# A change to a kernel

A Trainium2 kernel in raw Bass. Each change is traced through the code before it is run; then its result is given, and at the end why.

## The inputs

From the reference program:

~~~python
kernel_name = 'mk_gps_d1_gnn_r32_6d92fe'
~~~

The reference program's inputs, by name, type and shape:

~~~text
x: float32 [625, 1024]
src: int32 [10000]
dst: int32 [10000]
L0_gnn_W: float32 [4, 1024, 256]
L0_gnn_a_l: float32 [4, 256]
L0_gnn_a_r: float32 [4, 256]
L0_mix_w_qkv: float32 [1024, 3072]
L0_mix_w_o: float32 [1024, 1024]
L0_ffn_weight: float32 [1024, 1024]
L0_ffn_bias: float32 [1024]
~~~

## The kernel

This version passes the check below. Parts that the changes do not touch are left out, as marked.

~~~python
import concourse.bass as bass
from concourse import mybir
# ... lines 3 to 9 stand in the diff
    N, D = x.shape
    P = 125
    NT = N // P
    KT = D // 128
    HEADS, F = 4, 256
    CH = 512
    DK, PAIR = 64, 128
    NPAIR = D // PAIR
    HP = NPAIR // 2
    E = edges.shape[1]
    ET = E // P
    SEG = ET // NT
    QUAD = 4
    HALF = (N + 1) // 2 + 1
    NPAD = 2 * ((N + 1) // 2)
    BASE = 4096
    GROUP_SEGS = [(0, 1), (2, 3), (4,)]
    NG = len(GROUP_SEGS)
    assert max(len(g) for g in GROUP_SEGS) * SEG * P < BASE and NT * P == N and ET * P == E
    MAGIC = 12582912.0
# ... lines 30 to 32 left out
    Z_CH, KV_CH, Q_CH = 2, 4, 2
    RQ = (Z_CH + KV_CH) * KT
    UPS = 2 * NT
    NU = D // CH * KT
    ctx = ExitStack()
    with ctx:
# ... lines 39 to 45 stand in the diff
        def sb(name, shape, dtype=f32):
            return ctx.enter_context(nc.sbuf_tensor(name, shape, dtype))
        x_sb = at("x_sb", [P, NT, D], f32, 0)
        act_hi = at("act_hi", [128, KT, N], f32r, 20480)
        act_lo = at("act_lo", [128, KT, N], f32r, 40480)
        z_hi = at("z_hi", [P, NT, D], f32r, AREA)
# ... lines 52 to 59 stand in the diff
        dst_f = at("dst_f", [P, ET], f32, AREA + 57984)
        src_half = at("src_half", [P, ET], f32, AREA + 58304)
        src_worth = at("src_worth", [P, ET], f32, AREA + 58624)
        wo_hi = at("wo_hi", [128, KT, D], f32r, AREA)
        wo_lo = at("wo_lo", [128, KT, D], f32r, AREA + 32768)
# ... lines 65 to 76 stand in the diff
        exp_a = at("exp_a", [P, N], f32, GAT + 5024)
        exp_b = at("exp_b", [P, N], f32, GAT + 7552)
        prob = at("prob", [P, 2, N], f32, GAT + 10080)
        pt_hi = at("pt_hi", [P, NT, P], f32r, GAT + 15104)
# ... lines 81 to 96 stand in the diff
        bn = sb("bn", [P, 2, 6])
        mv = sb("mv", [P, NT, 2])
        ln = sb("ln", [P, NT, 9])
        elr = sb("elr", [P, NT, 2 * HEADS])
# ... lines 101 to 106 left out
        abs_sum = sb("abs_sum", [128, NU + 1])
        scales = sb("scales", [128, 8])
        ps = ctx.enter_context(nc.psum_tensor("ps", [128, 8, 512], f32))
        pt_ps = ps[:, 5:7, :].rearrange("p b (c q) -> p (b c) q", q=128)
        AGG = 7
# ... lines 112 to 117 stand in the diff
        consts = sem("consts")
        kv_zero = sem("kv_zero")
        idx = sem("idx")
        oh_ready, oh_used = sem("oh_ready"), sem("oh_used")
# ... lines 122 to 129 stand in the diff
        proj_done = sem("proj_done")
        z_hi_ready, z_used = sem("z_hi_ready"), sem("z_used")
        el = sem("el")
        el_ps, el_free = sem("el_ps"), sem("el_free")
# ... lines 134 to 137 left out
        agg_done, agg_free = sem("agg_done"), sem("agg_free")
        rs = sem("rs")
        kq_copy, kq_min, kq_exp, kq_ready = sem("kq_copy"), sem("kq_min"), sem("kq_exp"), sem("kq_ready")
        ones_v, kv_done, kv_free = sem("ones_v"), sem("kv_done"), sem("kv_free")
        qt_done, qt_free = sem("qt_done"), sem("qt_free")
        f_abs, fscale, fs_ps = sem("f_abs"), sem("fscale"), sem("fs_ps")
# ... lines 144 to 156 stand in the diff
        def unit(u):
            return u // NT, u % NT
        def stream_q(i):
            return RQ + i if i < QUAD else RQ + QUAD + 2 * (i - QUAD) + 1
        def stream_o(i):
            return RQ + QUAD + 2 * i if i < NU - QUAD else RQ + NU + i
        NSTREAM = RQ + 2 * NU
        EARLY = RQ + QUAD
        block = ctx.enter_context(nc.Block())
        @block.sync
        def _(sp):
            sp.dma_start(edge_i[:], edges.rearrange("a (p t) -> p a t", p=P)).then_inc(edges_in, 16)
            for t in range(NT):
                sp.dma_start(x_sb[:, t, :], x[t * P:(t + 1) * P, :]).then_inc(x_in[t], 16)
                if t < QUAD:
                    sp.dma_start(w_raw[:, t, :], weights[t]).then_inc(raw_in[t], 16)
            sp.dma_start(alr[:], bass.AP(a_lr.tensor, 0, [[0, P], [1, 2 * D]])).then_inc(alr_in, 16)
            def load_quad(q):
                for s in range(QUAD):
# ... lines 176 to 207 stand in the diff
                    sp.dma_start(out[t * P:(t + 1) * P, c * CH:(c + 1) * CH],
                                 x_sb[:, t, c * CH:(c + 1) * CH]).then_inc(stored, 16)
            sp.wait_ge(stored, 16 * 2 * NT)
        @block.gpsimd
        def _(pool):
# ... lines 213 to 215 left out
            pool.memset(ones[:], 1.0).then_inc(consts, 1)
            pool.memset(ident[:], 0.0).then_inc(consts, 1)
            pool.wait_ge(consts, 4)
# ... lines 219 to 229 stand in the diff
                                   w_hi[:, i % QUAD, :].bitcast(f32), ALU.subtract).then_inc(w_ready, 1)
            def lo_o(i):
                c, k = i // KT, i % KT
                pool.wait_ge(w_hi_ready, stream_o(i) + 1)
                pool.tensor_tensor(wo_lo[:, k, c * CH:(c + 1) * CH], w_raw[:, stream_o(i) % QUAD, :],
                                   wo_hi[:, k, c * CH:(c + 1) * CH].bitcast(f32),
                                   ALU.subtract).then_inc(w_ready, 1)
            for i in range(NU):
                lo_o(i)
                if i + QUAD < NU:
# ... lines 240 to 272 stand in the diff
                if k < KT - 1:
                    act.wait_ge(w_used, ci * (KT - 1) + (k + 1))
                else:
# ... lines 276 to 298 stand in the diff
                act.wait_ge(pr, un * 2 + 1)
                act.activation(exp_a[:], score[:, b, :], ACT.Exp, bias=sm[:, u, 2:3]).then_inc(exps, 1)
# ... lines 301 to 309 stand in the diff
                            act.activation(el_rows[:, a, :].rearrange("p (c q) -> p c q", q=P),
                                           pt_ps[:P, 0:NT, :P], ACT.Copy).then_inc(el_free, 1)
                        exps_of(0, j * UPS)
                    if g in UNIT_STEPS:
                        u = UNIT_STEPS.index(g)
                        act.wait_ge(pt_done, j * UPS + (u + 1))
                        act.wait_ge(agg_done, j * UPS + (u + 1))
# ... lines 317 to 372 stand in the diff
                    act.activation(act_hi[:, 4 * b:4 * b + 4, t * P:(t + 1) * P],
                                   ps[:, 4 + b, :].rearrange("p (c q) -> p c q", q=128)[:, :, :P],
                                   ACT.Copy).then_inc(attn_hi, 1)
# ... lines 376 to 381 stand in the diff
                c = ln[:, t, :]
                dve.reciprocal(c[:, 2:3], c[:, 1:2]).then_inc(signal, 1)
                dve.wait_ge(signal, n + 1)
                dve.tensor_tensor(c[:, 3:4], c[:, 2:3], c[:, 2:3], ALU.mult).then_inc(signal, 1)
                dve.wait_ge(signal, n + 2)
                dve.tensor_tensor(c[:, 4:5], c[:, 3:4], c[:, 0:1], ALU.mult).then_inc(signal, 1)
                dve.wait_ge(signal, n + 3)
                dve.tensor_scalar(c[:, 5:6], c[:, 4:5], -0.5, 1.5, ALU.mult, ALU.add).then_inc(signal, 1)
                dve.wait_ge(signal, n + 4)
                dve.tensor_tensor(c[:, 6:7], c[:, 5:6], c[:, 2:3], ALU.mult).then_inc(signal, 1)
                dve.wait_ge(signal, n + 5)
# ... lines 393 to 396 left out
            dve.wait_ge(idx, 3)
            dve.tensor_copy(src_half[:], half_i[:, 0, :]).then_inc(idx, 1)
# ... lines 399 to 442 stand in the diff
                pk, un, cs = packed[:, g, :, :], unpack[:], csum[:]
                dve.tensor_scalar(un, pk, -BASE / 2.0 + 48.0, 1.0 / BASE, ALU.add, ALU.mult).then_inc(up, 1)
# ... lines 445 to 473 left out
            with dve.Fori(0, Z_CH) as c:
                for nt in range(NT):
                    for a in range(2):
                        for side in range(2):
# ... lines 478 to 480 left out
                            dve.scalar_tensor_tensor(
                                out=junk[:], in0=tmp[:, nt, a * F:(a + 1) * F], scalar=1.0,
                                in1=alr[:, side, ds(c * CH + a * F, F)], op0=ALU.mult, op1=ALU.mult,
                                accum_out=elr[:, nt, ds(c * 2 + (side * HEADS + a), 1)]).then_inc(el, 1)
                    dve.wait_ge(el, (c * NT + nt) * ELS + (ELS + 1))
                    dve.wait_ge(z_hi_ready, c * NT + (nt + 1))
# ... lines 487 to 503 stand in the diff
                er = sm[:, u, 5:6]
                s0 = un * 6
                dve.tensor_scalar(er, elr[:, dt, ds(j * 2 + (HEADS + a), 1)], 0.0, None, ALU.add).then_inc(st, 1)
# ... lines 507 to 544 left out
            with dve.Fori(0, 2) as j:
# ... lines 546 to 564 left out
                for b in range(2):
                    dve.wait_ge(kv_done, j * 2 + (b + 2))
                    dve.wait_ge(kv_zero, 1)
                    for h in range(2):
                        rws = slice(h * DK, (h + 1) * DK)
                        src = ps[rws, 5 + b, :2 * (PAIR + 1)].rearrange("p (r f) -> p r f", f=PAIR + 1)
# ... lines 571 to 595 stand in the diff
                    dve.wait_ge(num_done, 3 * t + b + 1)
                    src = ps[:P, 5 + b, :n * (PAIR + 2)].rearrange("p (r f) -> p r f", f=PAIR + 2)
                    dve.tensor_scalar(den[:, t % 2, 6 * b:6 * b + 2 * n].rearrange("p (r h) -> p r h", h=2),
                                      src[:, :, PAIR:PAIR + 2], DEN_EPS, None, ALU.add).then_inc(at_v, 1)
# ... lines 600 to 617 left out
            def second_ln(t):
# ... lines 619 to 624 left out
                for h in range(2):
                    dve.bn_stats(bn[:, h, :], x_sb[:, t, h * CH:(h + 1) * CH]).then_inc(x1, 1)
                dve.wait_ge(x1, n + 4)
                dve.bn_aggr(mv[:, t, :], bn[:].rearrange("p a b -> p (a b)")).then_inc(x1, 1)
# ... lines 629 to 636 stand in the diff
            dve.wait_ge(kq_ready, 5 * NT)
            attention(0)
            attn_split(0)
            for t in range(NT):
# ... lines 641 to 648 stand in the diff
            dve.wait_ge(gm_ps, 1)
            dve.reduce_max(gmax[:], ps[0:1, 4, :P], axis=AX.X).then_inc(gm, 1)
            dve.wait_ge(gm_ps, 2)
            dve.tensor_scalar(scales[:P, 3:4], ps[:P, 5, 0:1], 1.0 / 127.0, None, ALU.mult).then_inc(gm, 1)
            dve.wait_ge(gm, 3)
            dve.reciprocal(scales[:P, 4:5], scales[:P, 3:4]).then_inc(quant, 1)
            dve.scalar_tensor_tensor(scales[:P, 5:6], scales[:P, 3:4], -1.0, scales[:P, 0:1],
                                     ALU.mult, ALU.mult).then_inc(quant, 1)
            dve.wait_ge(quant, 2)
# ... lines 658 to 677 stand in the diff
                    dve.wait_ge(ffn_done, 2 * t + c + 1)
                    dve.scalar_tensor_tensor(x_sb[:, t, c * CH:(c + 1) * CH], ps[:P, 2 * (t % 2) + c, :],
# ... lines 680 to 690 stand in the diff
            def three_pass(dst, a, b, first, last):
                pe.matmul(dst, a[0], b[0], start=first, stop=False)
                pe.matmul(dst, a[0], b[1], start=False, stop=False)
                return pe.matmul(dst, a[1], b[0], start=False, stop=last)
            def row_transposes(n):
# ... lines 696 to 707 stand in the diff
                    if g > 0:
# ... lines 709 to 728 stand in the diff
                for nt in range(NT):
                    if k == 0:
                        pe.wait_ge(bank_free, (ci + NG - 1) * NT + (nt + 1))
                    rws = slice(nt * P, (nt + 1) * P)
                    last = three_pass(ps[:P, nt, :], (act_hi[:, k, rws], act_lo[:, k, rws]),
                                      (w_hi[:, slot, :], w_lo[:, slot, :]), k == 0, k == KT - 1)
                    if k == KT - 1:
                        last.then_inc(proj_done, 1)
                if k < KT - 1:
                    last.then_inc(w_used, 1)
# ... lines 739 to 744 stand in the diff
            pe.sem_inc(kv_free, 1)
            with pe.Fori(0, 2) as j:
                for g in range(2 * KT):
                    u = UNIT_STEPS.index(g) if g in UNIT_STEPS else None
                    if u is not None:
# ... lines 750 to 752 left out
                        for s in range(NT):
                            last = pe.transpose(pt_ps[:P, s, :P], prob[:, u % 2, s * P:(s + 1) * P], ident[:P, :P])
# ... lines 755 to 777 left out
                for b in range(2):
                    for r in range(2):
                        pr_ = 2 * b + r
                        for nt in range(NT):
                            last = pe.matmul(ps[:, 5 + b, r * (PAIR + 1):(r + 1) * (PAIR + 1)],
# ... lines 783 to 806 stand in the diff
                    last = pe.matmul(ps[:P, 5 + b, i * (PAIR + 2):(i + 1) * (PAIR + 2)],
                                     q_t[:, r, t * P:(t + 1) * P], kv_blocks[:, r, :], start=True, stop=True)
                    if i == 2 or r == NPAIR - 1:
                        last.then_inc(num_done, 1)
            def attn_transposes(t):
                for b in range(2):
                    pe.wait_ge(attn_ready, 6 * (t + 1))
                    for c in range(4):
                        last = pe.transpose(ps[:, 4 + b, c * 128:c * 128 + P],
# ... lines 816 to 822 stand in the diff
                if t + 1 < NT:
                    pe.wait_ge(attn_lo, 2 * (t + 1))
# ... lines 825 to 866 left out
    rows, cols = w.shape
# ... lines 868 to 875 left out
    first = 4
# ... lines 877 to 904 left out
~~~

## The check

Each version is built for the chip and then run in the instruction-level simulator with its race detector on. The run must end, and the outputs must be finite and agree with the reference within bounds. A version can fail by a data race, a semaphore race, a deadlock, NaN or inf, wrong values, a read of memory that it has not written, or a refusal by the build. The simulator fills memory that was never written with NaN and refuses most reads of bytes that still belong to an earlier tile.

## Change 1, to the kernel above

~~~diff
--- before.py
+++ after.py
@@ -3,7 +3,7 @@
 from contextlib import ExitStack
 def gps_layer(nc, x, edges, a_lr, weights, ffn_weights, bias, out):
     f32, f32r, bf16 = mybir.dt.float32, mybir.dt.float32r, mybir.dt.bfloat16
-    f16, i16, i32 = mybir.dt.float16, mybir.dt.int16, mybir.dt.int32
+    f16, i16, i32, fp8 = mybir.dt.float16, mybir.dt.int16, mybir.dt.int32, mybir.dt.float8e4
     ALU, ACT = mybir.AluOpType, mybir.ActivationFunctionType
     AX = mybir.AxisListType
     ds = bass.ds
@@ -39,7 +39,8 @@
         base = (nc.sbuf_base + 31) // 32 * 32
         AREA = 60480
         RAW, WHI, WLO = 126016, 134208, 142400
-        KVO, CNT, MSK, ELB, GAT, TMP, END = 150592, 154752, 161024, 167296, 177312, 197472, 207712
+        KVO, CNT, MSK, ELB, GAT = 150592, 154752, 161024, 167296, 172320
+        PHI, TERN, TMP, FRAW, IOTA, END = 174752, 184992, 193184, 203424, 207520, 208800
         ctx.enter_context(nc.sbuf_tensor("arena", [128, END], mybir.dt.uint8))
         def at(name, shape, dtype, offset):
             return nc.alloc_sbuf_tensor_at(name, shape, dtype, offset=base + offset)
@@ -52,8 +53,10 @@
         z_lo = at("z_lo", [P, NT, D], f32r, AREA + 20480)
         k_sb = at("k_sb", [P, NT, CH], f32, AREA + 40960)
         v_sb = at("v_sb", [P, NT, HP, PAIR + 1], f32, AREA + 51200)
-        onehot_dst = at("onehot_dst", [P, QUAD, NPAD], bf16, AREA + 40960)
-        onehot_src = at("onehot_src", [P, QUAD, HALF], bf16, AREA + 45984)
+        onehot_dst = at("onehot_dst", [P, SEG, NPAD], bf16, AREA)
+        onehot_src = at("onehot_src", [P, SEG, HALF], bf16, AREA + 20032)
+        csum = at("csum", [P, NT, HALF], f32, AREA + 32768)
+        row_t_sb = at("row_t_sb", [128, 2, 4, P], f32, AREA + 40960)
         alr = at("alr", [P, 2, D], f32, AREA + 48512)
         edge_i = at("edge_i", [P, 2, ET], i32, AREA + 56704)
         half_i = at("half_i", [P, 2, ET], i32, AREA + 57344)
@@ -65,12 +68,11 @@
         w_raw = at("w_raw", [128, QUAD, CH], f32, RAW)
         w_hi = at("w_hi", [128, QUAD, CH], f32r, WHI)
         w_lo = at("w_lo", [128, QUAD, CH], f32r, WLO)
-        tern = at("tern", [128, KT, D], bf16, WHI)
+        tern = at("tern", [128, KT, D], fp8, TERN)
         kv_blocks = at("kv_blocks", [128, NPAIR, PAIR + 2], f32, KVO)
         counts = at("counts", [P, NT, NPAD], i16, CNT)
         no_edge = at("no_edge", [P, NT, NPAD], bf16, MSK)
         el_rows = at("el_rows", [P, 2, N], f32, ELB)
-        csum = at("csum", [P, NT, HALF], f32, ELB)
         q_t = at("q_t", [128, NPAIR, N], f32, CNT)
         packed = at("packed", [P, NG, NT, HALF], f32, GAT)
         score = at("score", [P, 2, N], f32, GAT)
@@ -81,16 +83,16 @@
         pt_lo = at("pt_lo", [P, NT, P], f32r, GAT + 17632)
         diag = at("diag", [P, 2, NT, P], f32, GAT + 10080)
         junk = at("junk", [P, F], f32, GAT)
-        mags = at("mags", [P, D], f32, RAW)
-        phi_q = at("phi_q", [P, NT, CH], f32, GAT)
-        f_raw = at("f_raw", [128, 2, CH], f32, GAT + 10240)
-        above = at("above", [128, 2, CH], bf16, GAT + 14336)
-        bias_sb = at("bias_sb", [P, D], f32, GAT)
-        quant_t = at("quant_t", [128, 2, KT, 128], bf16, GAT + 4096)
+        centred = at("centred", [P, NT, D], f32, RAW)
+        phi_q = at("phi_q", [P, NT, CH], f32, PHI)
+        f_raw = at("f_raw", [128, 2, CH], f32, FRAW)
+        above = at("above", [128, 2, CH], fp8, IOTA)
+        bias_sb = at("bias_sb", [P, D], f32, PHI)
+        quant_t = at("quant_t", [128, 2, KT, 128], bf16, PHI + 4096)
         tmp = at("tmp", [P, NT, CH], f32, TMP)
         unpack = at("unpack", [P, NT, HALF], f32, TMP)
         rows = at("rows", [P, 2, D], f32, TMP)
-        iota = sb("iota", [P, NPAD], f16)
+        iota = at("iota", [P, NPAD], f16, IOTA)
         ident = sb("ident", [128, 128])
         ones = sb("ones", [128, 128])
         zeros = sb("zeros", [P, P], f16)
@@ -112,6 +114,7 @@
         def sem(name):
             return ctx.enter_context(nc.semaphore(name))
         edges_in, alr_in, bias_in = sem("edges_in"), sem("alr_in"), sem("bias_in")
+        row_t_in = sem("row_t_in")
         x_in = [sem(f"x_in{t}") for t in range(NT)]
         raw_in = [sem(f"raw_in{s}") for s in range(QUAD)]
         f_in = [sem(f"f_in{s}") for s in range(2)]
@@ -122,8 +125,8 @@
         count_done = sem("count_done")
         bank_free = sem("bank_free")
         ln_a, ln_std = sem("ln_a"), sem("ln_std")
-        row_ready, row_t = sem("row_ready"), sem("row_t")
-        act_hi_ready, act_ready = sem("act_hi_ready"), sem("act_ready")
+        row_mid, row_ready, row_t = sem("row_mid"), sem("row_ready"), sem("row_t")
+        act_ready = sem("act_ready")
         up = sem("up")
         w_hi_ready, w_ready = sem("w_hi_ready"), sem("w_ready")
         w_used = sem("w_used")
@@ -144,13 +147,16 @@
         f_above, f_tern = sem("f_above"), sem("f_tern")
         num_done, at_v, attn_ready = sem("num_done"), sem("at_v"), sem("attn_ready")
         attn_t, attn_hi, attn_lo = sem("attn_t"), sem("attn_hi"), sem("attn_lo")
-        wo_done, x1, mags_ready = sem("wo_done"), sem("x1"), sem("mags_ready")
+        wo_done, x1, centred_in = sem("wo_done"), sem("x1"), sem("centred_in")
         gm, gm_ps = sem("gm"), sem("gm_ps")
         quant, quant_ps, quant_ready = sem("quant"), sem("quant_ps"), sem("quant_ready")
         biased, ffn_done, y_ready, stored = sem("biased"), sem("ffn_done"), sem("y_ready"), sem("stored")
         X1S = 14
+        LNS = 10
         ELS = 4
         EL0 = 1 + Z_CH * NT * ELS
+        QT_STEP = 2 * KT - NT
+        TERN_FIRST = 6
         NUNIT = HEADS * NT
         UNIT_STEPS = [5, 6, 7, 9, 10, 11, 12, 13, 14, 15]
         EL_STEP = 3
@@ -176,32 +182,31 @@
                     sp.wait_ge(w_ready, q * QUAD + (s + 1 - QUAD))
                     sp.dma_start(w_raw[:, s, :], weights[ds(q * QUAD + s, 1)].rearrange("a p n -> p (a n)"))\
                       .then_inc(raw_in[s], 16)
-            QA = EARLY // QUAD
-            with sp.Fori(1, QA + 1) as q:
-                load_quad(q)
-            sp.wait_ge(agg_done, NUNIT + 1)
             for s in range(2):
                 sp.dma_start(f_raw[:, s, :], ffn_weights[s]).then_inc(f_in[s], 16)
-            with sp.Fori(QA + 1, NSTREAM // QUAD) as q:
+            with sp.Fori(1, NU // 2) as h:
+                for s in range(2):
+                    sp.wait_ge(f_abs, h * 2 + (s - 1))
+                    sp.dma_start(f_raw[:, s, :], ffn_weights[ds(h * 2 + s, 1)].rearrange("a p n -> p (a n)"))\
+                      .then_inc(f_in[s], 16)
+            for s in range(2):
+                sp.wait_ge(f_abs, NU + s - 1)
+                sp.dma_start(f_raw[:, s, :], ffn_weights[s]).then_inc(f_in[s], 16)
+            QA = EARLY // QUAD + 1
+            with sp.Fori(1, QA) as q:
+                load_quad(q)
+            with sp.Fori(QA, NSTREAM // QUAD) as q:
                 load_quad(q)
                 for s in range(2):
-                    sp.wait_ge(f_abs, (q - QA) * 2 + (s - 1))
-                    sp.dma_start(f_raw[:, s, :],
-                                 ffn_weights[ds((q - QA) * 2 + s, 1)].rearrange("a p n -> p (a n)"))\
+                    u = (q - QA) * 2 + (s + 2)
+                    sp.wait_ge(f_tern, u - 1)
+                    sp.dma_start(f_raw[:, s, :], ffn_weights[ds(u, 1)].rearrange("a p n -> p (a n)"))\
                       .then_inc(f_in[s], 16)
-            for u in range(2 * (NSTREAM // QUAD - QA), NU):
-                sp.wait_ge(f_abs, u - 1)
-                sp.dma_start(f_raw[:, u % 2, :], ffn_weights[u]).then_inc(f_in[u % 2], 16)
-            for u in range(2):
-                sp.wait_ge(f_abs, NU + u - 1)
+            for u in range(2 + 2 * (NSTREAM // QUAD - QA), NU):
+                sp.wait_ge(f_tern, u - 1)
                 sp.dma_start(f_raw[:, u % 2, :], ffn_weights[u]).then_inc(f_in[u % 2], 16)
             sp.wait_ge(qt_done, 2 * NT)
             sp.dma_start(bias_sb[:], bass.AP(bias.tensor, 0, [[0, P], [1, D]])).then_inc(bias_in, 16)
-            with sp.Fori(1, NU // 2) as h:
-                for s in range(2):
-                    sp.wait_ge(f_tern, h * 2 + (s - 1))
-                    sp.dma_start(f_raw[:, s, :], ffn_weights[ds(h * 2 + s, 1)].rearrange("a p n -> p (a n)"))\
-                      .then_inc(f_in[s], 16)
             for t in range(NT):
                 for c in range(2):
                     sp.wait_ge(y_ready, 2 * t + c + 1)
@@ -219,11 +224,20 @@
             pool.affine_select(out=ident[:], in_=ident[:], compare_op=ALU.not_equal, fill=1.0, base=0,
                                pattern=[[-1, 128]], channel_multiplier=1).then_inc(consts, 1)
             pool.memset(kv_blocks[:], 0.0).then_inc(kv_zero, 1)
-            with pool.Fori(0, EARLY // QUAD) as q:
+            def lo_quad(q):
                 for s in range(QUAD):
                     pool.wait_ge(w_hi_ready, q * QUAD + (s + 1))
                     pool.tensor_tensor(w_lo[:, s, :], w_raw[:, s, :], w_hi[:, s, :].bitcast(f32),
                                        ALU.subtract).then_inc(w_ready, 1)
+            lo_quad(0)
+            for t in range(NT):
+                for b in range(2):
+                    pool.wait_ge(row_t_in, 2 * t + b + 1)
+                    sl = (slice(None), slice(4 * b, 4 * b + 4), slice(t * P, (t + 1) * P))
+                    pool.tensor_tensor(act_lo[sl], row_t_sb[:, b, :, :], act_hi[sl].bitcast(f32),
+                                       ALU.subtract).then_inc(act_ready, 1)
+            with pool.Fori(1, EARLY // QUAD) as q:
+                lo_quad(q)
             def lo_q(i):
                 pool.wait_ge(w_hi_ready, stream_q(i) + 1)
                 pool.tensor_tensor(w_lo[:, i % QUAD, :], w_raw[:, stream_q(i) % QUAD, :],
@@ -240,33 +254,58 @@
                     lo_q(i + QUAD)
             pool.wait_ge(bias_in, 16)
             for t in range(NT):
-                pool.wait_ge(quant, 3 + 2 * t + 1)
+                pool.wait_ge(centred_in, t + 1)
                 pool.tensor_tensor(x_sb[:, t, :], x_sb[:, t, :], bias_sb[:], ALU.add).then_inc(biased, 1)
         @block.scalar
         def _(act):
             def hi_unit(slot):
                 act.activation(w_hi[:, slot, :], w_raw[:, slot, :], ACT.Copy).then_inc(w_hi_ready, 1)
-            def ln_std_of(t):
-                act.wait_ge(ln_a, 9 * t + 4)
+            def row(t):
+                act.wait_ge(ln_a, LNS * t + 5)
                 act.activation(ln[:, t, 1:2], ln[:, t, 0:1], ACT.Sqrt).then_inc(ln_std, 1)
+                if t >= 2:
+                    act.wait_ge(row_t, 2 * (t - 1))
+                act.activation(rows[:, t % 2, :], x_sb[:, t, :], ACT.Identity, bias=ln[:, t, 7:8]).then_inc(row_mid, 1)
+                act.wait_ge(row_mid, t + 1)
+                act.wait_ge(ln_a, LNS * (t + 1))
+                act.activation(rows[:, t % 2, :], rows[:, t % 2, :], ACT.Identity, scale=ln[:, t, 6:7])\
+                   .then_inc(row_ready, 1)
             def split_rows(t):
                 for b in range(2):
+                    src = pt_ps[:, 4 * b:4 * b + 4, :P]
                     act.wait_ge(row_t, 2 * t + b + 1)
-                    act.activation(act_hi[:, 4 * b:4 * b + 4, t * P:(t + 1) * P], pt_ps[:, 4 * b:4 * b + 4, :P],
-                                   ACT.Copy).then_inc(act_hi_ready, 1)
+                    act.activation(act_hi[:, 4 * b:4 * b + 4, t * P:(t + 1) * P], src, ACT.Copy)
+                    if t >= 1:
+                        act.wait_ge(act_ready, 2 * (t - 1) + b + 1)
+                    act.activation(row_t_sb[:, b, :, :], src, ACT.Copy).then_inc(row_t_in, 1)
+            def copy_counts(g):
+                for nt in range(NT):
+                    act.wait_ge(count_done, g * NT + nt + 1)
+                    act.activation(packed[:, g, nt, :], ps[:P, nt, :HALF], ACT.Copy).then_inc(bank_free, 1)
+            def abs_of(us):
+                for u in us:
+                    act.wait_ge(f_in[u % 2], 16 * (u // 2 + 1))
+                    act.activation(f_raw[:, u % 2, :], f_raw[:, u % 2, :], ACT.Abs,
+                                   accum_out=abs_sum[:, u:u + 1]).then_inc(f_abs, 1)
             for s in range(QUAD):
                 act.wait_ge(raw_in[s], 16)
                 hi_unit(s)
-            for n in range(NT):
-                ln_std_of(n)
-                for g, segs in enumerate(GROUP_SEGS):
-                    if n == segs[-1]:
-                        for nt in range(NT):
-                            act.wait_ge(count_done, g * NT + nt + 1)
-                            act.activation(packed[:, g, nt, :], ps[:P, nt, :HALF], ACT.Copy).then_inc(bank_free, 1)
-                if n >= 1:
-                    split_rows(n - 1)
-            split_rows(NT - 1)
+            row(0)
+            split_rows(0)
+            row(1)
+            abs_of(range(0, 4))
+            copy_counts(0)
+            split_rows(1)
+            row(2)
+            abs_of(range(4, 10))
+            split_rows(2)
+            row(3)
+            row(4)
+            abs_of(range(10, NU))
+            copy_counts(1)
+            split_rows(3)
+            split_rows(4)
+            copy_counts(2)
             def step_split(ci, k, q):
                 s = k % QUAD
                 act.wait_ge(raw_in[s], q * 16 + 16)
@@ -276,23 +315,29 @@
                     act.wait_ge(proj_done, ci * NT + NT)
                 hi_unit(s)
             with act.Fori(0, Z_CH) as c:
-                for k in range(KT):
+                for k in range(KT - 1):
                     step_split(c, k, c * 2 + (k // QUAD + 1))
                 for nt in range(NT):
                     act.wait_ge(proj_done, c * NT + (nt + 1))
                     act.wait_ge(z_used, c * NT + (nt + 1))
                     act.activation(tmp[:, nt, :], ps[:P, nt, :], ACT.Copy).then_inc(bank_free, 1)
+                step_split(c, KT - 1, c * 2 + 2)
+                for nt in range(NT):
                     act.wait_ge(bank_free, (c + NG) * NT + (nt + 1))
                     act.activation(z_hi[:, nt, ds(c * CH, CH)], tmp[:, nt, :], ACT.Copy).then_inc(z_hi_ready, 1)
-            def phi(dst, round_):
-                for nt in range(NT):
+            def phi(dst, ci, round_, between=None):
+                def exp(nt):
                     act.wait_ge(kq_min, round_ * NT + (nt + 1))
                     act.activation(dst[:, nt, :], dst[:, nt, :], ACT.Exp).then_inc(kq_exp, 1)
-            def copy_banks(ci, round_):
                 for nt in range(NT):
                     act.wait_ge(proj_done, ci * NT + (nt + 1))
                     act.wait_ge(kq_ready, round_ * NT + (nt + 1))
                     act.activation(tmp[:, nt, :], ps[:P, nt, :], ACT.Copy).then_inc(bank_free, 1)
+                    if nt >= 1:
+                        exp(nt - 1)
+                if between:
+                    between()
+                exp(NT - 1)
             def exps_of(u, un):
                 b = u % 2
                 act.wait_ge(st, un * 6 + 6)
@@ -301,9 +346,6 @@
                 act.activation(exp_b[:], score[:, b, :], ACT.Exp, bias=sm[:, u, 3:4], scale=SLOPE).then_inc(exps, 1)
             with act.Fori(0, 2) as j:
                 for g in range(2 * KT):
-                    if g == KT:
-                        copy_banks(j * 2 + Z_CH, j)
-                        phi(k_sb, j)
                     if g == EL_STEP + 1:
                         for a in range(2):
                             act.wait_ge(el_ps, j * 2 + (a + 1))
@@ -317,56 +359,55 @@
                         act.activation(pt_hi[:], pt_ps[:P, 0:NT, :P], ACT.Copy).then_inc(pt_hi_ready, 1)
                         if u + 1 < UPS:
                             exps_of(u + 1, j * UPS + (u + 1))
-                    step_split(j * 2 + (Z_CH + g // KT), g % KT, (j * 2 + (Z_CH + g // KT)) * 2 + ((g % KT) // QUAD + 1))
-                for nt in range(NT):
-                    act.wait_ge(proj_done, (j * 2 + (Z_CH + 1)) * NT + (nt + 1))
-                    act.wait_ge(ones_v, 1)
-                    act.wait_ge(kv_done, j * 2 + 1)
-                    act.activation(v_sb[:, nt, :, 0:PAIR], ps[:P, nt, :].rearrange("p (r f) -> p r f", f=PAIR),
-                                   ACT.Copy).then_inc(bank_free, 1)
+                    def split():
+                        ci = j * 2 + (Z_CH + g // KT)
+                        step_split(ci, g % KT, ci * 2 + (g % KT // QUAD + 1))
+                    if g == KT - 1:
+                        phi(k_sb, j * 2 + Z_CH, j, split)
+                    elif g == 2 * KT - 1:
+                        for nt in range(NT):
+                            act.wait_ge(proj_done, (j * 2 + (Z_CH + 1)) * NT + (nt + 1))
+                            act.wait_ge(ones_v, 1)
+                            act.wait_ge(kv_done, j * 2 + 1)
+                            act.activation(v_sb[:, nt, :, 0:PAIR],
+                                           ps[:P, nt, :].rearrange("p (r f) -> p r f", f=PAIR),
+                                           ACT.Copy).then_inc(bank_free, 1)
+                        split()
+                    else:
+                        split()
             def hi_at(dst, pos):
                 act.wait_ge(raw_in[pos % QUAD], 16 * (pos // QUAD + 1))
                 act.activation(dst, w_raw[:, pos % QUAD, :], ACT.Copy).then_inc(w_hi_ready, 1)
-            def copy_q_t(c):
-                for t in range(NT):
-                    i = c * NT + t
-                    act.wait_ge(qt_done, i + 1)
-                    act.activation(q_t[:, HP * c:HP * c + HP, t * P:(t + 1) * P],
-                                   pt_ps[:, 4 * (i % 2):4 * (i % 2) + 4, :P], ACT.Copy).then_inc(qt_free, 1)
-            def abs_of(u):
-                act.wait_ge(f_in[u % 2], 16 * (u // 2 + 1))
-                act.activation(f_raw[:, u % 2, :], f_raw[:, u % 2, :], ACT.Abs,
-                               accum_out=abs_sum[:, u:u + 1]).then_inc(f_abs, 1)
-            act.wait_ge(agg_done, NUNIT + 1)
-            act.wait_ge(kv_done, 2 * 2 + 1)
-            for i in range(NU):
-                ci = Z_CH + KV_CH + i // KT
-                if i == KT:
-                    copy_banks(ci - 1, 2)
-                    phi(phi_q, 2)
-                if i == KT + 5:
-                    copy_q_t(0)
-                hi_at(wo_hi[:, i % KT, i // KT * CH:(i // KT + 1) * CH], stream_o(i))
+            def hi_q(i):
+                ci, k = Z_CH + KV_CH + i // KT, i % KT
                 if i + QUAD < NU:
-                    k = i % KT
                     if k < KT - 1:
                         act.wait_ge(w_used, ci * (KT - 1) + k + 1)
                     else:
                         act.wait_ge(proj_done, ci * NT + NT)
                     hi_at(w_hi[:, i % QUAD, :], stream_q(i + QUAD))
-                if i >= 2:
-                    abs_of(i - 2)
-            copy_banks(Z_CH + KV_CH + 1, 3)
-            phi(phi_q, 3)
-            for u in (NU - 2, NU - 1):
-                abs_of(u)
-            copy_q_t(1)
+            def copy_q_t(i):
+                c, t = i // NT, i % NT
+                act.wait_ge(qt_done, i + 1)
+                act.activation(q_t[:, HP * c:HP * c + HP, t * P:(t + 1) * P],
+                               pt_ps[:, 4 * (i % 2):4 * (i % 2) + 4, :P], ACT.Copy).then_inc(qt_free, 1)
+            act.wait_ge(agg_done, NUNIT + 1)
+            act.wait_ge(kv_done, 2 * 2 + 1)
+            for i in range(NU):
+                ci = Z_CH + KV_CH + i // KT
+                hi_at(wo_hi[:, i % KT, i // KT * CH:(i // KT + 1) * CH], stream_o(i))
+                if i % KT == KT - 1:
+                    phi(phi_q, ci, 2 + i // KT, lambda: hi_q(i))
+                else:
+                    hi_q(i)
+                if i >= QT_STEP:
+                    copy_q_t(i - QT_STEP)
+            for i in range(NT, 2 * NT):
+                copy_q_t(i)
             def second_ln(t):
                 act.wait_ge(x1, X1S * t + 7)
+                act.activation(centred[:, t, :], x_sb[:, t, :], ACT.Identity, bias=ln[:, t, 7:8]).then_inc(centred_in, 1)
                 act.activation(ln[:, t, 1:2], ln[:, t, 0:1], ACT.Sqrt).then_inc(ln_std, 1)
-                if t >= 1:
-                    act.wait_ge(x1, X1S * (t - 1) + 8)
-                act.activation(mags[:], x_sb[:, t, :], ACT.Abs, bias=ln[:, t, 7:8]).then_inc(mags_ready, 1)
             for t in range(NT):
                 for b in range(2):
                     act.wait_ge(attn_t, 2 * t + b + 1)
@@ -376,6 +417,14 @@
                 if t >= 1:
                     second_ln(t - 1)
             second_ln(NT - 1)
+            for t in range(NT):
+                for b in range(2):
+                    act.wait_ge(quant_ps, 2 * t + b + 1)
+                    if t >= 2:
+                        act.wait_ge(ffn_done, 2 * (t - 1))
+                    act.activation(quant_t[:, t % 2, 4 * b:4 * b + 4, :P],
+                                   ps[:, 6 + b, :].rearrange("p (c q) -> p c q", q=128)[:, :, :P],
+                                   ACT.Copy, bias=-MAGIC).then_inc(quant_ready, 1)
         @block.vector
         def _(dve):
             def rstd(t, signal, n):
@@ -399,44 +448,35 @@
             dve.tensor_scalar(src_worth[:], half_i[:, 1, :], float(BASE - 1), 1.0, ALU.mult, ALU.add).then_inc(idx, 1)
             dve.wait_ge(idx, 5)
             dve.wait_ge(consts, 5)
-            def lo_rows(t):
-                for b in range(2):
-                    dve.wait_ge(act_hi_ready, 2 * t + b + 1)
-                    sl = (slice(None), slice(4 * b, 4 * b + 4), slice(t * P, (t + 1) * P))
-                    dve.tensor_tensor(act_lo[sl], pt_ps[:, 4 * b:4 * b + 4, :P], act_hi[sl].bitcast(f32),
-                                      ALU.subtract).then_inc(act_ready, 1)
             def onehots(n):
                 with dve.Fori(n * SEG // QUAD, (n + 1) * SEG // QUAD) as q:
+                    slot = (q - n * SEG // QUAD) * QUAD
                     for s in range(QUAD):
                         dve.wait_ge(oh_used, q * QUAD + (s + 1))
-                        dve.tensor_scalar(onehot_dst[:, s, :], iota[:], dst_f[:, ds(q * QUAD + s, 1)], None,
+                        dve.tensor_scalar(onehot_dst[:, ds(slot + s, 1), :].rearrange("p a n -> p (a n)"), iota[:], dst_f[:, ds(q * QUAD + s, 1)], None,
                                           ALU.is_equal).then_inc(oh_ready, 1)
-                        dve.tensor_scalar(onehot_src[:, s, :], iota[:, :HALF], src_half[:, ds(q * QUAD + s, 1)],
+                        dve.tensor_scalar(onehot_src[:, ds(slot + s, 1), :].rearrange("p a n -> p (a n)"), iota[:, :HALF], src_half[:, ds(q * QUAD + s, 1)],
                                           src_worth[:, ds(q * QUAD + s, 1)], ALU.is_equal, ALU.mult)\
                            .then_inc(oh_ready, 1)
-            def layernorm(n):
-                if n >= 2:
-                    lo_rows(n - 2)
+            def statistics(n):
                 dve.wait_ge(x_in[n], 16)
                 for h in range(2):
                     dve.bn_stats(bn[:, h, :], x_sb[:, n, h * CH:(h + 1) * CH]).then_inc(ln_a, 1)
-                dve.wait_ge(ln_a, 9 * n + 2)
+                dve.wait_ge(ln_a, LNS * n + 2)
                 dve.bn_aggr(mv[:, n, :], bn[:].rearrange("p a b -> p (a b)")).then_inc(ln_a, 1)
-                dve.wait_ge(ln_a, 9 * n + 3)
+                dve.wait_ge(ln_a, LNS * n + 3)
                 dve.tensor_scalar(ln[:, n, 0:1], mv[:, n, 1:2], LN_EPS, None, ALU.add).then_inc(ln_a, 1)
+                dve.tensor_scalar(ln[:, n, 7:8], mv[:, n, 0:1], -1.0, None, ALU.mult).then_inc(ln_a, 1)
                 dve.wait_ge(ln_std, n + 1)
-                rstd(n, ln_a, 9 * n + 4)
-                if n >= 2:
-                    dve.wait_ge(row_t, 2 * (n - 1))
-                dve.tensor_scalar(rows[:, n % 2, :], x_sb[:, n, :], mv[:, n, 0:1], ln[:, n, 6:7],
-                                  ALU.subtract, ALU.mult).then_inc(row_ready, 1)
+                rstd(n, ln_a, LNS * n + 5)
             for n in range(NT - 1):
                 onehots(n)
-                layernorm(n)
-            layernorm(NT - 1)
+                statistics(n)
+            statistics(NT - 1)
             onehots(NT - 1)
-            lo_rows(NT - 2)
-            lo_rows(NT - 1)
+            dve.wait_ge(f_abs, NU)
+            dve.reduce_sum(abs_sum[:, NU:NU + 1], abs_sum[:, :NU], axis=AX.X).then_inc(fscale, 1)
+            dve.wait_ge(row_t, 2 * NT)
             ups = 0
             dve.wait_ge(bank_free, NG * NT)
             for g in range(NG):
@@ -487,17 +527,26 @@
                     dve.tensor_tensor(z_lo[:, nt, ds(c * CH, CH)], tmp[:, nt, :],
                                       z_hi[:, nt, ds(c * CH, CH)].bitcast(f32), ALU.subtract).then_inc(z_used, 1)
             dve.wait_ge(z_used, (1 + Z_CH) * NT)
+            dve.wait_ge(fs_ps, 1)
+            dve.tensor_scalar(scales[:, 0:1], ps[:, 7, 0:1], 1.0 / (D * D), None, ALU.mult).then_inc(fscale, 1)
+            dve.wait_ge(fscale, 2)
+            dve.tensor_scalar(scales[:, 1:2], scales[:, 0:1], 0.5, None, ALU.mult).then_inc(fscale, 1)
+            dve.tensor_scalar(scales[:, 2:3], scales[:, 0:1], -0.5, None, ALU.mult).then_inc(fscale, 1)
+            dve.wait_ge(fscale, 4)
             dve.sem_inc(kq_ready, NT)
             dve.memset(v_sb[:, :, :, PAIR:PAIR + 1], 1.0).then_inc(ones_v, 1)
             dve.sem_inc(pr, 1)
             def phi(dst, round_, ci):
+                def end(nt):
+                    dve.wait_ge(kq_exp, round_ * NT + (nt + 1))
+                    dve.scalar_tensor_tensor(dst[:, nt, :], tmp[:, nt, :], 1.0, dst[:, nt, :],
+                                             ALU.add, ALU.max).then_inc(kq_ready, 1)
                 for nt in range(NT):
                     dve.wait_ge(bank_free, (ci + NG) * NT + (nt + 1))
                     dve.tensor_scalar(dst[:, nt, :], tmp[:, nt, :], 0.0, None, ALU.min).then_inc(kq_min, 1)
-                for nt in range(NT):
-                    dve.wait_ge(kq_exp, round_ * NT + (nt + 1))
-                    dve.scalar_tensor_tensor(dst[:, nt, :], tmp[:, nt, :], 1.0, dst[:, nt, :],
-                                             ALU.add, ALU.max).then_inc(kq_ready, 1)
+                    if nt >= 1:
+                        end(nt - 1)
+                end(NT - 1)
             def scores(u, j):
                 a, dt = unit(u)
                 un = j * UPS + u
@@ -571,25 +620,23 @@
                         dst = kv_blocks[rws, ds(j * HP + 2 * b, 2), :]
                         dve.tensor_copy(dst[:, :, h * DK:(h + 1) * DK], src[:, :, h * DK:(h + 1) * DK]).then_inc(kv_free, 1)
                         dve.tensor_copy(dst[:, :, PAIR + h:PAIR + h + 1], src[:, :, PAIR:PAIR + 1]).then_inc(kv_free, 1)
-            phi(phi_q, 2, Z_CH + KV_CH)
-            phi(phi_q, 3, Z_CH + KV_CH + 1)
-            dve.wait_ge(f_abs, NU)
-            dve.reduce_sum(abs_sum[:, NU:NU + 1], abs_sum[:, :NU], axis=AX.X).then_inc(fscale, 1)
-            dve.wait_ge(fs_ps, 1)
-            dve.tensor_scalar(scales[:, 0:1], ps[:, 7, 0:1], 1.0 / (D * D), None, ALU.mult).then_inc(fscale, 1)
-            dve.wait_ge(fscale, 2)
-            dve.tensor_scalar(scales[:, 1:2], scales[:, 0:1], 0.5, None, ALU.mult).then_inc(fscale, 1)
-            dve.tensor_scalar(scales[:, 2:3], scales[:, 0:1], -0.5, None, ALU.mult).then_inc(fscale, 1)
-            dve.wait_ge(fscale, 4)
             def ternary(u):
                 b, c, k = u % 2, u // KT, u % KT
                 dve.wait_ge(f_in[b], 16 * ((NU + u) // 2 + 1))
                 if u >= 2:
                     dve.wait_ge(f_tern, u - 1)
-                dve.tensor_scalar(above[:, b, :], f_raw[:, b, :], scales[:, 1:2], None, ALU.is_gt).then_inc(f_above, 1)
+                dve.tensor_scalar(above[:, b, :], f_raw[:, b, :], scales[:, 1:2], None, ALU.is_gt,
+                                  saturate=False).then_inc(f_above, 1)
                 dve.wait_ge(f_above, u + 1)
                 dve.scalar_tensor_tensor(tern[:, k, c * CH:(c + 1) * CH], f_raw[:, b, :], scales[:, 2:3],
-                                         above[:, b, :], ALU.is_lt, ALU.subtract).then_inc(f_tern, 1)
+                                         above[:, b, :], ALU.is_lt, ALU.subtract,
+                                         saturate=False).then_inc(f_tern, 1)
+            for u in range(TERN_FIRST):
+                ternary(u)
+            phi(phi_q, 2, Z_CH + KV_CH)
+            for u in range(TERN_FIRST, NU):
+                ternary(u)
+            phi(phi_q, 3, Z_CH + KV_CH + 1)
             PB = [3, 3, 2]
             def attention(t):
                 for b, n in enumerate(PB):
@@ -629,8 +676,9 @@
                 dve.wait_ge(x1, n + 5)
                 dve.tensor_scalar(ln[:, t, 0:1], mv[:, t, 1:2], LN_EPS, None, ALU.add).then_inc(x1, 1)
                 dve.tensor_scalar(ln[:, t, 7:8], mv[:, t, 0:1], -1.0, None, ALU.mult).then_inc(x1, 1)
-                dve.wait_ge(mags_ready, t + 1)
-                dve.reduce_max(ln[:, t, 8:9], mags[:], axis=AX.X).then_inc(x1, 1)
+                dve.wait_ge(centred_in, t + 1)
+                dve.tensor_reduce(ln[:, t, 8:9], centred[:, t, :], axis=AX.X, op=ALU.max,
+                                  apply_absolute_value=True).then_inc(x1, 1)
                 dve.wait_ge(ln_std, NT + t + 1)
                 rstd(t, x1, n + 8)
                 dve.tensor_tensor(amax[:, t:t + 1], ln[:, t, 8:9], ln[:, t, 6:7], ALU.mult).then_inc(x1, 1)
@@ -641,8 +689,6 @@
                 if t + 1 < NT:
                     attention(t + 1)
                     attn_split(t + 1)
-                for u in range(4 * t, min(4 * t + 4, NU)):
-                    ternary(u)
                 second_ln(t)
             dve.wait_ge(x1, X1S * NT)
             dve.reduce_max(amax[:, NT:NT + 1], amax[:, :NT], axis=AX.X).then_inc(gm, 1)
@@ -658,20 +704,10 @@
             dve.tensor_scalar(ln[:, :, 5], ln[:, :, 6], scales[:P, 4:5], None, ALU.mult).then_inc(quant, 1)
             dve.wait_ge(quant, 3)
             def quantise(t):
-                if t >= 2:
-                    dve.wait_ge(quant_ps, 2 * (t - 1))
-                dve.tensor_scalar(rows[:, t % 2, :], x_sb[:, t, :], mv[:, t, 0:1], ln[:, t, 5:6],
-                                  ALU.subtract, ALU.mult).then_inc(quant, 1)
+                dve.tensor_scalar(rows[:, t % 2, :], centred[:, t, :], ln[:, t, 5:6], 127.0,
+                                  ALU.mult, ALU.min).then_inc(quant, 1)
                 dve.wait_ge(quant, 3 + 2 * t + 1)
-                dve.tensor_scalar(rows[:, t % 2, :], rows[:, t % 2, :], 127.0, MAGIC, ALU.min, ALU.add).then_inc(quant, 1)
-            def quantised(t):
-                for b in range(2):
-                    dve.wait_ge(quant_ps, 2 * t + b + 1)
-                    if t >= 2:
-                        dve.wait_ge(ffn_done, 2 * (t - 1))
-                    dve.tensor_scalar(quant_t[:, t % 2, 4 * b:4 * b + 4, :P],
-                                      ps[:, 6 + b, :].rearrange("p (c q) -> p c q", q=128)[:, :, :P],
-                                      MAGIC, -128.0, ALU.subtract, ALU.max).then_inc(quant_ready, 1)
+                dve.tensor_scalar(rows[:, t % 2, :], rows[:, t % 2, :], -128.0, MAGIC, ALU.max, ALU.add).then_inc(quant, 1)
             def finish(t):
                 dve.wait_ge(biased, t + 1)
                 for c in range(2):
@@ -680,11 +716,11 @@
                                              scales[:P, 5:6], x_sb[:, t, c * CH:(c + 1) * CH],
                                              ALU.mult, ALU.add).then_inc(y_ready, 1)
             quantise(0)
-            quantised(0)
+            quantise(1)
             for t in range(NT):
-                if t + 1 < NT:
-                    quantise(t + 1)
-                    quantised(t + 1)
+                if t + 2 < NT:
+                    dve.wait_ge(quant_ps, 2 * (t + 1))
+                    quantise(t + 2)
                 finish(t)
         @block.tensor
         def _(pe):
@@ -696,12 +732,24 @@
                 pe.wait_ge(row_ready, n + 1)
                 for b in range(2):
                     if n > 0:
-                        pe.wait_ge(act_ready, 2 * (n - 1) + b + 1)
+                        pe.wait_ge(row_t_in, 2 * (n - 1) + b + 1)
                     for c in range(4):
                         last = pe.transpose(pt_ps[:, 4 * b + c, :P],
                                             rows[:, n % 2, (4 * b + c) * 128:(4 * b + c + 1) * 128], ident[:P, :P])
                     last.then_inc(row_t, 1)
-            pe.sem_inc(oh_used, QUAD)
+            def count(n, first, end):
+                with pe.Fori(first // QUAD, end // QUAD) as q:
+                    slot = (q - n * SEG // QUAD) * QUAD
+                    for s in range(QUAD):
+                        pe.wait_ge(oh_ready, q * (2 * QUAD) + (2 * s + 2))
+                        for nt in range(NT):
+                            last = pe.matmul(
+                                ps[:P, nt, :HALF],
+                                onehot_dst[:, ds(slot + s, 1), nt * P:(nt + 1) * P].rearrange("p a n -> p (a n)"),
+                                onehot_src[:, ds(slot + s, 1), :].rearrange("p a n -> p (a n)"),
+                                start=False, stop=False)
+                        last.then_inc(oh_used, 1)
+            pe.sem_inc(oh_used, SEG)
             pe.wait_ge(consts, 5)
             for g, segs in enumerate(GROUP_SEGS):
                 for nt in range(NT):
@@ -709,20 +757,19 @@
                         pe.wait_ge(bank_free, (g - 1) * NT + nt + 1)
                     pe.matmul(ps[:P, nt, :HALF], zeros[:], iota[:, :HALF], start=True, stop=False)
                 for n in segs:
-                    with pe.Fori(n * SEG // QUAD, (n + 1) * SEG // QUAD) as q:
-                        for s in range(QUAD):
-                            pe.wait_ge(oh_ready, q * (2 * QUAD) + (2 * s + 2))
-                            for nt in range(NT):
-                                last = pe.matmul(ps[:P, nt, :HALF], onehot_dst[:, s, nt * P:(nt + 1) * P],
-                                                 onehot_src[:, s, :], start=False, stop=False)
-                            last.then_inc(oh_used, 1)
+                    if n >= 1:
+                        row_transposes(n - 1)
+                    first, half, end = (n * SEG + h * SEG // 2 for h in range(3))
+                    if n < NT - 1:
+                        count(n, first, end)
+                    else:
+                        count(n, first, half)
+                        row_transposes(n)
+                        count(n, half, end)
                     if n == segs[-1]:
                         for nt in range(NT):
                             pe.matmul(ps[:P, nt, :HALF], zeros[:], iota[:, :HALF], start=False,
                                       stop=True).then_inc(count_done, 1)
-                    if n >= 1:
-                        row_transposes(n - 1)
-            row_transposes(NT - 1)
             pe.wait_ge(act_ready, 2 * NT)
             def step(ci, k, unit_no, slot):
                 pe.wait_ge(w_ready, unit_no)
@@ -739,6 +786,8 @@
             with pe.Fori(0, Z_CH) as c:
                 for k in range(KT):
                     step(c, k, c * KT + (k + 1), k % QUAD)
+            pe.wait_ge(fscale, 1)
+            pe.matmul(ps[:, 7, 0:1], ones[:], abs_sum[:, NU:NU + 1], start=True, stop=True).then_inc(fs_ps, 1)
             pe.sem_inc(kv_done, 1)
             pe.sem_inc(agg_done, 1)
             pe.sem_inc(agg_free, 1)
@@ -783,24 +832,22 @@
                                              k_sb[:, nt, pr_ * PAIR:(pr_ + 1) * PAIR], v_sb[:, nt, pr_, :],
                                              start=nt == 0, stop=nt == NT - 1)
                     last.then_inc(kv_done, 1)
-            def q_transposes(c):
-                for t in range(NT):
-                    i = c * NT + t
-                    pe.wait_ge(kq_ready, (3 + c) * NT + t + 1)
-                    if i >= 2:
-                        pe.wait_ge(qt_free, i - 1)
-                    for r in range(4):
-                        last = pe.transpose(pt_ps[:, 4 * (i % 2) + r, :P], phi_q[:, t, r * 128:(r + 1) * 128],
-                                            ident[:P, :P])
-                    last.then_inc(qt_done, 1)
+            def q_transposes(i):
+                pe.wait_ge(kq_ready, 3 * NT + i + 1)
+                if i >= 2:
+                    pe.wait_ge(qt_free, i - 1)
+                for r in range(HP):
+                    last = pe.transpose(pt_ps[:, 4 * (i % 2) + r, :P], phi_q[:, i % NT, r * 128:(r + 1) * 128],
+                                        ident[:P, :P])
+                last.then_inc(qt_done, 1)
             for i in range(NU):
+                if i == QT_STEP:
+                    pe.wait_ge(kv_free, 2 * 8 + 1)
+                if i >= QT_STEP:
+                    q_transposes(i - QT_STEP)
                 step(Z_CH + KV_CH + i // KT, i % KT, stream_q(i) + 1, i % QUAD)
-                if i == KT + 4:
-                    pe.wait_ge(kv_free, 2 * 8 + 1)
-                    q_transposes(0)
-            q_transposes(1)
-            pe.wait_ge(fscale, 1)
-            pe.matmul(ps[:, 7, 0:1], ones[:], abs_sum[:, NU:NU + 1], start=True, stop=True).then_inc(fs_ps, 1)
+            for i in range(NT, 2 * NT):
+                q_transposes(i)
             def numerator(t):
                 for r in range(NPAIR):
                     b, i = r // 3, r % 3
@@ -816,7 +863,6 @@
                                             rows[:, t % 2, (4 * b + c) * 128:(4 * b + c + 1) * 128], ident[:P, :P])
                     last.then_inc(attn_t, 1)
             pe.wait_ge(qt_free, 2 * NT)
-            pe.wait_ge(fscale, 2)
             numerator(0)
             attn_transposes(0)
             for t in range(NT):
~~~

### Trace

1. The hunks, in order.
- Layout: GAT moves to 172320, new PHI, TERN, FRAW and IOTA; one-hots get SEG slots; `csum`, `row_t_sb`, fp8 `tern` and `above`, and `centred` are placed; `iota` enters the arena.
- Semaphores: `row_t_in`, `row_mid` and `centred_in` are added; LNS becomes 10; QT_STEP and TERN_FIRST are new.
- SP: absolute-sum loads of `f_raw` come early, ternary loads run beside quads 14 to 19.
- Pool: `act_lo` subtraction; `biased` gated by `centred_in`.
- ACT: makes layernorm rows, reordered copies, interleaved `phi`, `quant_t` evacuation.
- DVE: `statistics`, early scales, ternary between the `phi` rounds, new quantise order.
- PE: transposes inside the counts, `fs_ps` matmul early, Q transposes among the steps.

2. Space. The buffers give N=625, P=125, NT=5, KT=8, HALF=314, NPAD=626, ET=80, SEG=16. One-hot destination is 16·626·2=20032, source ends at AREA+30080; `csum` is AREA+32768 to 39048; `row_t_sb` is AREA+40960 to 44960; `alr` starts at 48512. `q_t` is 154752+20000=174752, exactly PHI. PHI+10240=184992=TERN; +8192=193184=TMP; +10240=203424=FRAW; +4096=207520=IOTA; +1252=208772, below END 208800. END grows by 1088 while the separate 1252-byte `iota` goes, so total need does not grow.

3. Does an overlay hit live data? `tern` covers part of `packed`, `prob`, `pt_hi` and `pt_lo`. `ternary(0)` follows DVE's last `wait_ge(kv_done, j * 2 + (b + 2))`, value 5. The Trainium skill's TensorE page says matmuls complete in program order, so earlier aggregation reads are over. `above` replaces `iota`, whose last PE reader raises `count_done`, then ACT `bank_free`, which DVE awaited. `z_lo` overwrites `csum` on DVE itself, after its readers, whose `up` increments DVE has awaited. `centred` spans w_raw, w_hi and part of w_lo; it follows `x1` of the output projection, after the projection steps. The printed chain closes for w_hi and w_lo; the wo wait on `w_ready` is in left-out lines.

4. One-hot credit. PE starts with 16. Tile i waits `oh_used >= i+1`: tile 0 needs 1, tile 16 needs 17 (tile 0 consumed), tile 79 needs 80 (tile 63). Slots are i modulo 16, and `oh_ready` remains 2i+2. Correct.

5. Layernorm counts. Two bn_stats, bn_aggr, epsilon and negated mean make 5; `rstd` adds 5, giving 10. ACT waits 10t+5, then 10t+10; row slot reuse waits `row_t` 2(t-1), exactly tile t-2. The in-place second activation waits `row_mid`. DVE's `wait_ge(row_t, 2 * NT)` protects `rows` from `unpack` in TMP.

6. Is the uncounted `act_hi` copy visible to Pool? The following `row_t_sb` copy on ACT increments `row_t_in`, and the skill's PSUM page calls ScalarE strict FIFO. Pool and the next PE transposes wait that later increment. `row_t_sb` reuse waits `act_ready` 2(t-1)+b+1, the matching Pool read. PE's projections wait `act_ready` 10.

7. Does the opening order deadlock? PE count 0 needs only DVE one-hots 0; statistics 0 and ACT `row(0)` follow, then transposes 0. ACT's `copy_counts(0)` precedes `split_rows(1)`, matching PE: group 1 first waits `bank_free`, then transposes row 1. Statistics 4 precede one-hots 4, so `row(4)` needs only `row_t` 6. PE's last transposes wait `row_t_in` from `split_rows(3)`, issued before `split_rows(4)`. SP's early `f_abs` loop delays quad 1, but no earlier ACT, Pool or PE work needs that quad.

8. `f_raw` waits. First round: u=2 waits `f_abs` 1, u=15 waits 14; reloads 0 and 1 wait 15 and 16. QA=14, so quads 14 to 19 carry ternary u=2 to 13, waiting `f_tern` u-1; 14 and 15 follow. `f_in` for ternary 0 is 9·16, after eight loads per slot.

9. Does SP block on ternary while ACT needs weights for `phi`? At quad 16 it needs `f_tern` 6, met by the six ternaries before round 2. It then loads quad 17 before blocking on `f_tern` 7 and 8. Round 2 on ACT happens at i=7, using positions 66 and 67, both in quad 16. So round 2 proceeds, later ternaries resume SP, and o12 to o15 (76 to 79) arrive with quad 19. No cycle.

10. Interleaved `phi`: ACT copies bank nt, then exponentiates nt-1; DVE takes min nt, then ends nt-1. For nt=1, DVE has both copies, ACT has min 0, then DVE has exp 0. The last exp follows the split callback, whose weights are already loadable. The move from g=8 to g=7 retains the order around unit steps; v copies at g=15 follow that unit's `pt_hi`.

11. Q transposes. QT_STEP=11. Transpose 0 waits `kq_ready` 16, the first result of round 2 above the base 15; transpose 9 waits 25. Transpose 4 before step 15 needs `qt_free` 3, supplied by ACT at i=13. Could round 3 overwrite `phi_q` early? DVE min waits a bank copy gated by `proj_done` after step 15, behind transposes 0 to 4 in PE order. The bias load waits `qt_done` 10.

12. Bank 7. The scale matmul waits `fscale` 1; DVE reads after `fs_ps` and only later supplies the scores and `pt_lo` that aggregation needs. The removed `fscale` 2 wait is covered by that chain.

13. Operands. Ternary values -1, 0, 1 are exact in fp8; the FFN mixes fp8 with bf16 `quant_t`, and the Trainium skill does not say such a mix is refused. Pool's new operands are all SBUF. Clamping before MAGIC gives the same integers, and ACT subtracts MAGIC in fp32.

14. Quantise. Tiles 0 and 1 take separate slots; tile t+2 waits `quant_ps` 2(t+1), the read of tile t. ACT's write to `quant_t` waits `ffn_done` 2(t-1), tile t-2. Could PE write bank 6 or 7 for tile 1 while ACT still reads tile 0? Formerly DVE order also separated these; now a PE wait on `quant_ready` must. That code is left out, so this is the remaining doubt, not a shown fault. `x_sb` plus bias waits ACT's last needed read, `centred_in`, and `finish` waits `biased`.

15. No failing chain emerges. The riskiest printed new access is the round 3 write over `phi_q`, closed by `dve.wait_ge(bank_free, (ci + NG) * NT + (nt + 1))` through `proj_done`. The forecast is a pass, with the hidden PSUM reuse wait as the main reservation.

Verdict before the run: it passes the check (chance of passing: 77 in 100).

### Result

The version passed the check.

## Why change 1 passed

A near version failed with a data race:

~~~text
RaceCondition: Single-core race (core 0)
WRITE(phi_q_87) without proper synchronization with prior op READ(phi_q_87) which is PE instruction #1908, but this WRITE is only synchronized with PE instructions through #1907.
Prior Instruction I-5939 :  PE Matmult wait:S[qt_free]>=3 out=[dt.float32@ps_set+2560:[[4096, 128], [1, 125]]] in=[dt.float32@ident_set:[[128, 125], [1, 125]], dt.float32@phi_q_87_set+2048:[[2560, 125], [1, 128]]] start_tensor_calc=True stop_tensor_calc=True is_transpose=True tile_size=(128, 128) tile_position=(0, 0) 
[cut]
~~~

From that version to this one:

~~~diff
--- before.py
+++ after.py
@@ -842,9 +842,9 @@
                 last.then_inc(qt_done, 1)
             for i in range(NU):
-                step(Z_CH + KV_CH + i // KT, i % KT, stream_q(i) + 1, i % QUAD)
                 if i == QT_STEP:
                     pe.wait_ge(kv_free, 2 * 8 + 1)
                 if i >= QT_STEP:
                     q_transposes(i - QT_STEP)
+                step(Z_CH + KV_CH + i // KT, i % KT, stream_q(i) + 1, i % QUAD)
             for i in range(NT, 2 * NT):
                 q_transposes(i)
~~~

The weakest place is `phi_q`, which round 3 reuses while `q_transposes` still reads round 2. DVE's `tensor_scalar(dst[:, nt, :], ... ALU.min)` waits for `bank_free`. ACT raises that after `proj_done` reaches `ci * NT + (nt + 1)`, for `ci` 7 the values 36 to 40, all raised in step 15. So only PE work issued before those matmuls is covered.

In the passing code `q_transposes(i - QT_STEP)` stands before `step(...)`: transposes 0 to 4 run at `i` 11 to 15, the fifth ahead of step 15. The skill's TensorE page says matmuls start and complete in program order, so `proj_done` covers them.

The near version put `step` first. Its message names a read at `phi_q_87_set+2048`, which is 4 · 512, tile 4, first column block, with `qt_free` >= 3, so `q_transposes(4)`. It is PE #1908; the write is synchronized only through #1907, likely step 15's last matmul. The write is cut from the message; it is likely round 3's minimum on tile 4. The rule comes from the message: a write must be ordered after the read. The code supplies the order through the placement before `step`.

The trace in hindsight. The forecast was right. Step 11 decided it: "gated by `proj_done` after step 15, behind transposes 0 to 4 in PE order" is the order that the near version broke, and step 15 names that write as the riskiest. Recounted: `qt_free` 3 comes from copies 0 to 2, the last at `i` 13; `kq_ready` runs from 16 to 25. 

Steps 3 and 14 rested on left-out lines, for the `w_ready` wait and the `quant_ready` wait; step 13 leaned on the absence of a rule for fp8 with bf16, and step 6 read completion into a strict FIFO queue. The pass settles these for the simulator alone; on a chip they are not run.

To carry over. When transposes are interleaved with projection steps and their source buffer is refilled through those steps' completion counts, check that the last reader is issued before the matmul whose increment releases the refill.
